# Rebalanced interleaving of row maxima, rope, second layer norm, stores and weight setup across the engines

A Trainium2 kernel in raw Bass, reviewed for correctness before it was run.

## The reference

~~~python
import numpy as np
import jax
import jax.numpy as jnp
def _softmax(x, axis=-1):
    return jax.nn.softmax(x, axis=axis)
def _gelu(x):
    return jax.nn.gelu(x, approximate=True)
def _silu(x):
    return jax.nn.silu(x)
def _sigmoid(x):
    return jax.nn.sigmoid(x)
def _layernorm(x, axis=-1, eps=1e-05):
    m = jnp.mean(x, axis=axis, keepdims=True)
    v = jnp.var(x, axis=axis, keepdims=True)
    return (x - m) / jnp.sqrt(v + eps)
def _scatter_add(tgt, idx, src, axis=0):
    return tgt.at[idx].add(src)
def _segment_sum(src, seg, n):
    return jax.ops.segment_sum(src, seg, n)
kernel_name = 'mk_seq_postln_d1_jaxref_r4_5eac0b'
def setup_inputs(seed: int=0):
    np.random.seed(seed)
    _w = jnp.asarray
    def _L0_attn_setup():
        import jax, jax.numpy as jnp
        import numpy as np
        D_MODEL = 256
        NUM_HEADS = 16
        D_K = 256
        D_V = 256
        D_IN = 256
        THETA = 10000.0
        B, S = (2, 512)
        def _rope(t, theta):
            hd = t.shape[-1]
            inv_freq = 1.0 / theta ** (jnp.arange(0, hd, 2, dtype=jnp.float32) / hd)
            pos = jnp.arange(t.shape[-2], dtype=jnp.float32)
            ang = pos[:, None] * inv_freq[None, :]
            cos, sin = (jnp.cos(ang), jnp.sin(ang))
            tp = t.reshape(t.shape[:-1] + (hd // 2, 2))
            t0, t1 = (tp[..., 0], tp[..., 1])
            out = jnp.stack([t0 * cos - t1 * sin, t0 * sin + t1 * cos], axis=-1)
            return out.reshape(t.shape)
        key = jax.random.key(seed)
        k1, k2, k3, k4, k5 = jax.random.split(key, 5)
        std_qkv = (2.0 / (D_IN + D_K)) ** 0.5
        std_o = (2.0 / (D_V + D_MODEL)) ** 0.5
        x = jax.random.normal(k1, (B, S, D_IN), jnp.float32)
        wq = jax.random.normal(k2, (D_IN, D_K), jnp.float32) * std_qkv
        wk = jax.random.normal(k3, (D_IN, D_K), jnp.float32) * std_qkv
        wv = jax.random.normal(k4, (D_IN, D_V), jnp.float32) * std_qkv
        wo = jax.random.normal(k5, (D_V, D_MODEL), jnp.float32) * std_o
        return {'x': x, 'wq': wq, 'wk': wk, 'wv': wv, 'wo': wo}
    _L0_attn_in = _L0_attn_setup()
    def _L0_ffn_setup():
        import jax, jax.numpy as jnp
        import numpy as np
        import math
        D_IN = 256
        FEATURES = (1024, 1024, 256)
        BATCH, SEQ = (8, 512)
        def _conn_dense(kernel_bool, x):
            w = jnp.where(kernel_bool, jnp.float32(1.0), jnp.float32(-1.0))
            return x @ w
        key = jax.random.key(seed)
        kx, kk0, kk1, kk2 = jax.random.split(key, 4)
        x = jax.random.normal(kx, (BATCH, SEQ, D_IN), dtype=jnp.float32)
        k0 = jax.random.randint(kk0, (2 * D_IN, FEATURES[0]), 0, 2).astype(jnp.bool_)
        k1 = jax.random.randint(kk1, (FEATURES[0], FEATURES[1]), 0, 2).astype(jnp.bool_)
        k2 = jax.random.randint(kk2, (FEATURES[1], FEATURES[2]), 0, 2).astype(jnp.bool_)
        s0 = jnp.asarray(1.0 / math.sqrt(2 * D_IN), dtype=jnp.float32)
        s1 = jnp.asarray(1.0 / math.sqrt(FEATURES[0]), dtype=jnp.float32)
        s2 = jnp.asarray(1.0 / math.sqrt(FEATURES[1]), dtype=jnp.float32)
        return {'x': x, 'k0': k0, 'k1': k1, 'k2': k2, 's0': s0, 's1': s1, 's2': s2}
    _L0_ffn_in = _L0_ffn_setup()
    _d = {'L0_attn_x': _L0_attn_in['x'], 'L0_attn_wq': _L0_attn_in['wq'], 'L0_attn_wk': _L0_attn_in['wk'], 'L0_attn_wv': _L0_attn_in['wv'], 'L0_attn_wo': _L0_attn_in['wo'], 'L0_ffn_k0': _L0_ffn_in['k0'], 'L0_ffn_k1': _L0_ffn_in['k1'], 'L0_ffn_k2': _L0_ffn_in['k2'], 'L0_ffn_s0': _L0_ffn_in['s0'], 'L0_ffn_s1': _L0_ffn_in['s1'], 'L0_ffn_s2': _L0_ffn_in['s2']}
    _x0 = _d['L0_attn_x']
    _d['L0_attn_x'] = jax.random.normal(jax.random.fold_in(jax.random.key(seed), 1), (8, 1024, 256), dtype=_x0.dtype)
    del _x0
    return _d
def reference(L0_attn_x, L0_attn_wq, L0_attn_wk, L0_attn_wv, L0_attn_wo, L0_ffn_k0, L0_ffn_k1, L0_ffn_k2, L0_ffn_s0, L0_ffn_s1, L0_ffn_s2):
    def _L0_attn_ref(x, wq, wk, wv, wo):
        import jax, jax.numpy as jnp
        import numpy as np
        D_MODEL = 256
        NUM_HEADS = 16
        D_K = 256
        D_V = 256
        D_IN = 256
        THETA = 10000.0
        B, S = (2, 512)
        def _rope(t, theta):
            hd = t.shape[-1]
            inv_freq = 1.0 / theta ** (jnp.arange(0, hd, 2, dtype=jnp.float32) / hd)
            pos = jnp.arange(t.shape[-2], dtype=jnp.float32)
            ang = pos[:, None] * inv_freq[None, :]
            cos, sin = (jnp.cos(ang), jnp.sin(ang))
            tp = t.reshape(t.shape[:-1] + (hd // 2, 2))
            t0, t1 = (tp[..., 0], tp[..., 1])
            out = jnp.stack([t0 * cos - t1 * sin, t0 * sin + t1 * cos], axis=-1)
            return out.reshape(t.shape)
        b, s, _ = x.shape
        hd = D_K // NUM_HEADS
        hdv = D_V // NUM_HEADS
        q = jnp.einsum('bsd,de->bse', x, wq).reshape(b, s, NUM_HEADS, hd).transpose(2, 0, 1, 3)
        k = jnp.einsum('bsd,de->bse', x, wk).reshape(b, s, NUM_HEADS, hd).transpose(2, 0, 1, 3)
        v = jnp.einsum('bsd,de->bse', x, wv).reshape(b, s, NUM_HEADS, hdv).transpose(2, 0, 1, 3)
        q = _rope(q, THETA)
        k = _rope(k, THETA)
        scale = 1.0 / jnp.sqrt(jnp.asarray(hd, jnp.float32))
        scores = jnp.einsum('hbqd,hbkd->hbqk', q, k) * scale
        causal = jnp.tril(jnp.ones((s, s), dtype=bool))
        scores = jnp.where(causal, scores, -jnp.inf)
        attn = jax.nn.softmax(scores, axis=-1)
        o = jnp.einsum('hbqk,hbkd->hbqd', attn, v)
        o = o.transpose(1, 2, 0, 3).reshape(b, s, D_V)
        return jnp.einsum('bsd,de->bse', o, wo)
    def _L0_ffn_ref(x, k0, k1, k2, s0, s1, s2):
        import jax, jax.numpy as jnp
        import numpy as np
        import math
        D_IN = 256
        FEATURES = (1024, 1024, 256)
        BATCH, SEQ = (8, 512)
        def _conn_dense(kernel_bool, x):
            w = jnp.where(kernel_bool, jnp.float32(1.0), jnp.float32(-1.0))
            return x @ w
        h = jnp.concatenate([x, -x], axis=-1)
        h = s0 * _conn_dense(k0, h)
        h = jax.nn.relu(h) * 2
        h = s1 * _conn_dense(k1, h)
        h = jax.nn.relu(h) * 2
        h = s2 * _conn_dense(k2, h)
        return h
    x = L0_attn_x
    x = _layernorm(x + _L0_attn_ref(x, L0_attn_wq, L0_attn_wk, L0_attn_wv, L0_attn_wo), axis=-1)
    x = _layernorm(x + _L0_ffn_ref(x, L0_ffn_k0, L0_ffn_k1, L0_ffn_k2, L0_ffn_s0, L0_ffn_s1, L0_ffn_s2), axis=-1)
    return x
_drawn_inputs = setup_inputs
def setup_inputs(seed=0):
    import zlib
    import numpy as np
    out = dict(_drawn_inputs(seed))
    spreads = {}
    factors = {}
    for name, (base, spread) in spreads.items():
        noise = np.random.default_rng([zlib.crc32(name.encode()), seed]).standard_normal(out[name].shape)
        drawn = base * np.exp(spread * noise) if base else spread * noise
        out[name] = jnp.asarray(drawn.astype(out[name].dtype))
    for name, factor in factors.items():
        out[name] = (out[name] * factor).astype(out[name].dtype)
    return out
~~~

## The kernel before

This version passed the check below.

Parts that the change does not touch are left out, as marked.

~~~python
from contextlib import ExitStack
import concourse.bass as bass
from concourse import mybir
import numpy as np
F32, BF16, F16, U8 = mybir.dt.float32, mybir.dt.bfloat16, mybir.dt.float16, mybir.dt.uint8
ALU, ACT, AX = mybir.AluOpType, mybir.ActivationFunctionType, mybir.AxisListType
P = 128
B, S, D = 8, 1024, 256
H, HD = 16, 16
T = S // P
F = 1024
HG = 4
G = H // HG
NC = D // P
BANK = 512
EPS = 1e-5
LOWEST = -3.0e38
SCALE = float(HD) ** -0.5
Q_PARTS = (0, 1, 2, 0, 1, 0)
K_PARTS = (0, 0, 0, 1, 1, 2)
KR = HD * len(Q_PARTS)
KM = KR + 3
W1_SCALE = 1.0 / 16
OUT_FACTOR = 2.0 * 2.0 * 2.0 / W1_SCALE
def spread(n, i, of):
    return n * (i + 1) // of - n * i // of
ST_UNITS = (
# ... lines 28 to 37 left out
NU = len(ST_UNITS)
DIAG = tuple(tuple(c for k, a, b, c in u if a == k * P) for u in ST_UNITS)
MASKED = tuple(u for u in range(NU) if DIAG[u])
MX_UNITS = (
    ((7, 0, 512, 0),),
    ((7, 512, 1024, 0),),
    ((6, 0, 512, 0),),
    ((6, 512, 896, 0), (0, 0, 128, 384)),
    ((5, 0, 512, 0),),
    ((5, 512, 768, 0), (1, 0, 256, 256)),
    ((4, 0, 512, 0),),
    ((3, 0, 512, 0),),
    ((2, 0, 384, 0), (4, 512, 640, 384)),
)
NMX = len(MX_UNITS)
TURN_LATER = 2
MX_ORDER = []
for g in range(G):
    for n in range(HG * NMX):
        MX_ORDER.append((g, n // NMX, n % NMX))
        if g > 0 and n == TURN_LATER - 1:
            MX_ORDER.append((g - 1, None, None))
MX_ORDER.append((G - 1, None, None))
MXB = len(MX_ORDER)
TURN_AT = [MX_ORDER.index((g, None, None)) for g in range(G)]
ROPE_BESIDE = (2, 1, 0, 2, 1, 0, 0, 0)
ROUND_AT = {10: (2, 0), 11: (2, 1), 14: (3, 0), 15: (3, 1)}
MX_BESIDE = ((2, 4, 5, 3, 4, 5, 5, 5, 1, 1, 1, 1), (5, 5, 5, 5, 5, 5, 5, 5, 1, 1, 1, 1))
MX_MLP = sum(map(sum, MX_BESIDE))
MX_FIRST = TURN_AT[0] + 9
OT_UNIT, XT_UNIT = 3, 6
def shares(total, weights):
    sums = [sum(weights[:i]) for i in range(len(weights) + 1)]
    return tuple(total * b // sums[-1] - total * a // sums[-1] for a, b in zip(sums, sums[1:]))
MX_AT = (shares(TURN_AT[2] - TURN_LATER + 1 - MX_MLP, (4, 3, 2, 2, 3, 4, 4, 4, 4, 4, 4))
         + shares(MXB - 2 - TURN_AT[2] + TURN_LATER, (4, 0, 4, 4, 0, 4, 4, 4, 4, 4, 0, 4, 4, 0)) + (0,) * (2 + NU))
MX_AT_FIRST = (shares(TURN_AT[1] + 1 - MX_FIRST, (4, 4, 4, 4, 4, 4, 4))
               + shares(MXB - 1 - TURN_AT[1] - 1, (4, 4) + (4, 4, 4, 0, 4, 4, 0, 4, 4) + (4, 4, 4, 0, 4, 4, 0))
               + (0,) * (2 + NU))
MX_ROPE_FIRST = (0, 0, 4, 0, 6, 0)
assert len(MX_AT) == len(MX_AT_FIRST) == G * NU
STACK_OF = (0, 1, 2, 0)
V_ROW = HD + 1
LAG = 2
RING = 3
def take(steps, n):
    if steps is not None:
        for _ in range(n):
            next(steps, None)
def first(b):
    return isinstance(b, int) and b == 0
def build(nc, x, wq, wk, wv, wo, k0, k1, k2, s0, s1, s2, cos, sin, ident, tri, out, scratch):
    with ExitStack() as ctx:
        def sb(name, shape, dt):
            return ctx.enter_context(nc.sbuf_tensor(name, shape, dt))
        def sem(name):
            return ctx.enter_context(nc.semaphore(name))
        psum = ctx.enter_context(nc.psum_tensor("psum", [P, 8, BANK], F32))
        w_qkv = sb("w_qkv", [P, NC, 3, D], F32)
        w_o = sb("w_o", [P, NC, D], F32)
        w0 = sb("w0", [P, NC, F], F16)
        w1 = sb("w1", [P, F // P, F], F16)
        w2 = sb("w2", [P, F // P, D], F16)
        cos_sb = sb("cos_sb", [P, S], F32)
        sin_sb = sb("sin_sb", [P, S], F32)
        id_sb = sb("id_sb", [P, P], F32)
        tri_sb = sb("tri_sb", [P, P], F32)
        s_in = sb("s_in", [P, 3], F32)
        s_sign = sb("s_sign", [P, 3], F32)
        s_abs = sb("s_abs", [P, 3], F32)
        s_prod = sb("s_prod", [P, 1], F32)
        factor = sb("factor", [P, 1], F32)
        minus_half = sb("minus_half", [P, T], F32)
        minus_one = sb("minus_one", [P, 1], F32)
        w1_scale = sb("w1_scale", [P, 1], F32)
        w1_bias = sb("w1_bias", [P, 1], F32)
        x_in = sb("x_in", [P, T, D], F32)
        x_res = sb("x_res", [P, T, D], F32)
# ... lines 116 to 129 left out
        k0_u8 = bits[:, 0:4 * F].rearrange("p (c n) -> p c n", c=4)
        k1_u8 = bits[:, 4 * F:12 * F].rearrange("p (c n) -> p c n", c=8)
        w0_diff = bits[:, 14 * F:18 * F].bitcast(F16).rearrange("p (c n) -> p c n", c=NC)
        k2_u8 = bits[:, 12 * F:14 * F].rearrange("p (c n) -> p c n", c=8)
        o_t = sb("o_t", [P, S], F32)
        attn = sb("attn", [P, T, D], F32)
# ... lines 136 to 194 left out
        NMASK = len(MASKED)
        def stacked_value(b, g):
            return b * 384 + 192 * (1 + (g == 3)) if STACK_OF[g] == 0 else b * 192 + 192
        block = ctx.enter_context(nc.Block())
        @block.sync
        def _(sp):
# ... lines 201 to 212 left out
            sp.dma_start(k0_u8, k0.rearrange("(c p) n -> p c n", p=P)).then_inc(w_in, 16)
            sp.dma_start(k1_u8, k1.rearrange("(c p) n -> p c n", p=P)).then_inc(w_in, 16)
            sp.dma_start(k2_u8, k2.rearrange("(c p) n -> p c n", p=P)).then_inc(w_in, 16)
            def store_parts(b, n):
                sp.wait_ge(parts_done, b * 4 + n + 1)
# ... lines 218 to 220 left out
            def stack(b, g):
# ... lines 222 to 228 left out
                for qk, st, parts_of in ((0, q_st, Q_PARTS), (1, k_st, K_PARTS)):
                    if row == 0:
                        sp.wait_ge(stored[qk], b * 32 + 16 * c + 16)
                        sp.sem_inc(sp_passed, 1)
                    for r in range(len(Q_PARTS)):
                        src = scratch[c, qk, parts_of[r], row:row + HG * HD, :].rearrange("(j d) n -> d j n", d=HD)
                        sp.dma_start(st[r * HD:(r + 1) * HD, buf, :, :], src).then_inc(stacked[buf], 16)
            def max_rows(b, g):
                sp.wait_ge(m_split, b * 4 + g + 1)
                sp.sem_inc(sp_passed, 1)
                for r in range(3):
                    sp.dma_start(q_st[KR + r:KR + r + 1, STACK_OF[g], :, :].rearrange("p j (t n) -> p (j t) n", n=P),
                                 m_parts[:, r, :]).then_inc(m_rows, 16)
            def load_x(nxt):
                sp.wait_ge(x_kept, nxt)
                sp.sem_inc(sp_passed, 1)
                sp.wait_ge(xt_mm, nxt * 2)
                sp.sem_inc(sp_passed, 1)
                sp.dma_start(x_in[:, :, :], x[nxt].rearrange("(t p) d -> p t d", p=P)).then_inc(x_loaded, 16)
            def store_out(f, c):
                sp.wait_ge(out_done, f * 8 + 4 * (c + 1))
                sp.sem_inc(sp_passed, 1)
                sp.dma_start(out[f, c * BANK:(c + 1) * BANK, :].rearrange("(t p) d -> p t d", p=P), y[:, :, :])\
                    .then_inc(out_stored, 16)
            def one(b, f, last=False):
                stack(b, 0)
                stack(b, 1)
                store_parts(b, 2)
                store_parts(b, 3)
                stack(b, 2)
                if not last:
                    load_x(b + 1)
                if f is not None:
                    store_out(f, 0)
                max_rows(b, 0)
                if f is not None:
                    store_out(f, 1)
                max_rows(b, 1)
                stack(b, 3)
                max_rows(b, 2)
                max_rows(b, 3)
                if not last:
                    store_parts(b + 1, 0)
                    store_parts(b + 1, 1)
            store_parts(0, 0)
            store_parts(0, 1)
            one(0, None)
            with sp.Fori(0, B - 2) as i:
                one(i + 1, i)
            one(B - 1, B - 2, last=True)
            store_out(B - 1, 0)
            store_out(B - 1, 1)
            sp.wait_ge(out_stored, B * 32 + 16)
        @block.tensor
        def _(pe):
            def turn(dst, src):
                return pe.matmul(dst, src, id_sb[:, :], start=True, stop=True, is_transpose=True,
                                 skip_group_check=True)
            def turn_x(b, h):
# ... lines 288 to 295 left out
            def project_v(b, h):
                if h:
                    pe.wait_ge(v_copied, b * 2 + 1)
                elif first(b):
                    pe.wait_ge(xt_copied, 2)
                else:
                    pe.wait_ge(exp_done, b * 72 - 1)
                for t in range(4 * h, 4 * h + 4):
# ... lines 304 to 308 left out
            def project_qk(b, n, h):
                bank = 6 if n == 3 else 4
                if h == 0:
                    if n == 0:
                        pe.wait_ge(xt_copied, b * 2 + 2)
                        if not first(b):
                            pe.wait_ge(mx_read, b * MXB)
                    elif n == 1:
                        pe.wait_ge(cos_done, b * 4 + 1)
                        if not first(b):
                            pe.wait_ge(normed, b * 4 - 1)
                    elif first(b):
                        pe.wait_ge(cos_done, 2)
                    else:
                        pe.wait_ge(res_done, b * T - (4 if n == 2 else 0))
                for c in range(NC):
                    mm = pe.matmul(psum[:, bank + h, :],
# ... lines 326 to 330 left out
            def turn_x1(f, h):
# ... lines 332 to 337 left out
                mm.then_inc(x1t_mm, 1)
            def mlp(f, k, steps=None):
                n = 0
                def bank():
# ... lines 342 to 384 left out
            def maxima(b):
                for e, (g, j, u) in enumerate(MX_ORDER):
# ... lines 387 to 389 left out
                    if j is None:
                        pe.wait_ge(mx_read, b * MXB + e - 1)
                        pe.wait_ge(m_found, b * 4 + g + 1)
                        turn(psum[:, 4 + e % 2, 0:P], m_col[:, :]).then_inc(mx_mm, 1)
# ... lines 394 to 397 left out
                    elif e >= 2:
                        pe.wait_ge(mx_read, b * MXB + e - 1)
                    for t, a, end, col in MX_UNITS[u]:
                        mm = pe.matmul(psum[:, 4 + e % 2, col:col + end - a],
# ... lines 402 to 421 left out
            def times_v(b, g, u):
# ... lines 423 to 427 left out
                if u in MASKED:
                    pe.wait_ge(mask_done, b * 4 * NMASK + NMASK * g + MASKED.index(u) + 1)
                pieces = ST_UNITS[u]
                (t, a, e, col) = pieces[0]
# ... lines 432 to 445 left out
            def turn_o(b, g):
# ... lines 447 to 450 left out
                mm.then_inc(ot_mm, 1)
            def attention(b, f, steps, last):
                taken = MX_MLP if f is not None else MX_FIRST
                for g in range(G):
                    for u in range(NU):
# ... lines 456 to 466 left out
                        if ot or xt:
                            scores_t(b, f, g, u, 1)
                            pe.wait_ge(mx_read, b * MXB + taken)
                            if g == G - 1 and not last:
                                pe.wait_ge(cos_done, (b + 1) * 4 + 1)
# ... lines 472 to 498 left out
            def out_project(b, f, last):
# ... lines 500 to 514 left out
                if not last:
                    pe.wait_ge(cos_done, (b + 1) * 4 + 2)
                pe.wait_ge(mx_read, b * MXB + MXB)
                pe.wait_ge(o_copied, b * 8 + 8)
                for t in range(T):
# ... lines 520 to 553 left out
            one(0, None)
            pe.wait_ge(weights_ready, 3)
            with pe.Fori(0, B - 2) as i:
                one(i + 1, i)
# ... lines 558 to 563 left out
        def _(act):
            def copy_xt(b, h):
                act.wait_ge(xt_mm, b * 2 + h + 1)
                act.activation(x_t[:, :, h * BANK:(h + 1) * BANK], psum[:, 4:6, :], ACT.Copy).then_inc(xt_copied, 1)
            def copy_v(b, h):
                act.wait_ge(v_mm, b * 2 + h + 1)
                act.activation(v_ones[:, 4 * h:4 * h + 4, :, 0:HD],
                               psum[:, 0:2, :].rearrange("p b (t h d) -> p (b t) h d", t=2, d=HD),
                               ACT.Copy).then_inc(v_copied, 1)
            def turn_x1(f):
                for h in range(2):
                    act.wait_ge(x1t_mm, f * 2 + h + 1)
                    act.activation(x1_hi[:, :, h * BANK:(h + 1) * BANK], psum[:, 2 * h:2 * h + 2, :], ACT.Copy)\
                        .then_inc(x1_hi_done, 1)
            def round_part(b, n, part):
                if part == 0:
                    act.wait_ge(stored[n % 2], b * 32 + 16)
                    act.wait_ge(turned_done, b * 4 + n + 1)
                    act.activation(parts[:, n % 2, 0, :], turned, ACT.Copy).then_inc(hi_done, 1)
                else:
                    act.wait_ge(rest_done, b * 4 + n + 1)
                    act.activation(parts[:, n % 2, 1, :], rest, ACT.Copy).then_inc(mid_done, 1)
            def mlp(f, k, b=None):
                for n in range(16):
                    if b is not None and n in ROUND_AT:
                        round_part(b, *ROUND_AT[n])
                    act.wait_ge(ff_mm, f * 40 + 20 * k + n + 1)
                    h = (h1 if n < 8 else h2)[0]
                    act.activation(h[:, n % 8, :], psum[:, n % 4, :], ACT.Relu).then_inc(h_hi, 1)
            def exps(b, g, u, h):
                act.wait_ge(st_mm, b * 72 + 18 * g + 2 * u + h + 1)
                U = NU * g + u
                if U >= RING and h == 0:
                    act.wait_ge(pv_done, b * 36 + U - RING + 1)
                act.activation(probs[:, U % RING, 2 * h:2 * h + 2, :], psum[:, 2 * h:2 * h + 2, :], ACT.Exp,
                               scale=SCALE).then_inc(exp_done, 1)
            def copy_o(b, g, h):
                act.wait_ge(pv_done, b * 36 + NU * g + (5 if h == 0 else NU))
                if g > 0:
                    act.wait_ge(ot_mm, b * 4 + g)
                act.activation(o_t[:, h * BANK:(h + 1) * BANK], psum[:, 6 + h, :], ACT.Copy).then_inc(o_copied, 1)
            def attention(b, last):
                for g in range(G):
                    for u in range(NU):
                        if u == LAG and g > 0:
                            copy_o(b, g - 1, 1)
                        exps(b, g, u, 0)
                        if u == XT_UNIT and g in (1, 2) and not last:
                            copy_xt(b + 1, g - 1)
                        exps(b, g, u, 1)
                        if u == NU - 1:
                            copy_o(b, g, 0)
                copy_o(b, G - 1, 1)
                if not last:
                    copy_v(b + 1, 0)
                    copy_v(b + 1, 1)
                for h in range(2):
                    act.wait_ge(at_mm, b * 2 + h + 1)
                    act.activation(attn_t[:, :, h * BANK:(h + 1) * BANK], psum[:, 2 - 2 * h:4 - 2 * h, :], ACT.Copy)\
                        .then_inc(at_copied, 1)
            def one(b, f, last=False):
                if f is not None:
                    turn_x1(f)
                    mlp(f, 0, b)
                    mlp(f, 1)
                else:
                    for n, part in ROUND_AT.values():
                        round_part(b, n, part)
                attention(b, last)
            for h in range(2):
                copy_xt(0, h)
            act.wait_ge(pool_ready, 1)
            for h in range(2):
                copy_v(0, h)
            act.wait_ge(setup_step, 8)
            act.activation(w1[:, :, :], k1_u8, ACT.Identity, scale=w1_scale[:, 0:1], bias=w1_bias[:, 0:1])\
                .then_inc(weights_ready, 1)
            act.activation(w2[:, :, :], k2_u8, ACT.Identity, scale=2.0, bias=minus_one[:, 0:1])\
                .then_inc(weights_ready, 1)
            act.activation(w0[:, :, :], w0_diff, ACT.Copy, scale=s_sign[:, 0:1]).then_inc(weights_ready, 1)
            act.wait_ge(weights_ready, 3)
            one(0, None)
            with act.Fori(0, B - 2) as i:
                one(i + 1, i)
            one(B - 1, B - 2, last=True)
            turn_x1(B - 1)
            mlp(B - 1, 0)
            mlp(B - 1, 1)
        @block.gpsimd
        def _(pool):
            pool.memset(v_all[:, :, :], 1.0).then_inc(pool_ready, 1)
            pool.wait_ge(pool_ready, 1)
            pool.memset(k_st[96:128, :, :, :], 1.0).then_inc(pool_ready, 1)
            def keep_x(b):
                pool.wait_ge(x_loaded, b * 16 + 16)
                if not first(b):
                    pool.wait_ge(res_done, b * T)
                pool.sem_inc(pool_passed, 1)
                pool.tensor_copy(x_res[:, :, :], x_in[:, :, :]).then_inc(x_kept, 1)
            def times_sin(b, n):
                pool.wait_ge(swap_done, b * 4 + n + 1)
                if n or not first(b):
                    pool.wait_ge(parts_done, b * 4 + n)
                pool.tensor_tensor(rest, swapped, sin_sb[:, :], ALU.mult).then_inc(sin_done, 1)
# ... lines 668 to 673 left out
                less(parts[:, n % 2, 2, :], rest, parts[:, n % 2, 1, :]).then_inc(parts_done, 1)
            def inv_std(done, eps_ready, n, dst, src, width):
                pool.wait_ge(eps_ready, n)
                pool.tensor_tensor(dst, src, minus_half[:, 0:width], ALU.pow).then_inc(done, 1)
            def masks(b, g, which=MASKED):
                for u in which:
                    pool.wait_ge(exp_done, b * 72 + 18 * g + 2 * u + 2)
                    pool.sem_inc(pool_passed, 1)
                    for col in DIAG[u]:
                        blk = probs[:, (NU * g + u) % RING, :, col:col + P]
                        op = pool.affine_select(out=blk, in_=blk, compare_op=ALU.is_ge, fill=0.0, base=0,
                                                pattern=[[0, HG], [1, P]], channel_multiplier=-1)
                    op.then_inc(mask_done, 1)
            def one(b, f, last=False):
                keep_x(b)
                times_sin(b, 2)
                split(b, 2)
                times_sin(b, 3)
                split(b, 3)
                if f is not None:
                    inv_std(rstd2_done, eps2_done, f * 2 + 1, rstd2[:, :], var_eps2[:, :], 4)
                masks(b, 0, MASKED[:2])
                if f is not None:
                    inv_std(rstd2_done, eps2_done, f * 2 + 2, rstd2[:, :], var_eps2[:, :], 4)
                masks(b, 0, MASKED[2:])
                for g in range(1, G - 1):
                    masks(b, g)
                masks(b, G - 1, MASKED[:1])
                if not last:
                    times_sin(b + 1, 0)
                masks(b, G - 1, MASKED[1:])
                if not last:
                    times_sin(b + 1, 1)
                for h in range(2):
                    inv_std(rstd_done, eps_done, b * 2 + h + 1, rstd[:, 4 * h:4 * h + 4], var_eps[:, 4 * h:4 * h + 4], 4)
            pool.wait_ge(pool_ready, 2)
            pool.wait_ge(ready, 1)
            pool.wait_ge(tables_in, 16 * 3)
            times_sin(0, 0)
            times_sin(0, 1)
            one(0, None)
            with pool.Fori(0, B - 2) as i:
                one(i + 1, i)
            one(B - 1, B - 2, last=True)
            inv_std(rstd2_done, eps2_done, (B - 1) * 2 + 1, rstd2[:, :], var_eps2[:, :], 4)
            inv_std(rstd2_done, eps2_done, (B - 1) * 2 + 2, rstd2[:, :], var_eps2[:, :], 4)
        @block.vector
        def _(dve):
            dumps = [0]
            SWAP = [i ^ 1 for i in range(32)]
            def rope(b, n):
                bank = 6 if n == 3 else 4
                ps = psum[:, bank:bank + 2, :].rearrange("p b n -> p (b n)")
                dve.wait_ge(qk_mm, b * 4 + n + 1)
                dve.sem_inc(dve_passed, 1)
                dve.stream_shuffle(swapped, ps, SWAP).then_inc(swap_done, 1)
                yield
                if n or not first(b):
                    dve.wait_ge(parts_done if n == 0 else rest_done, b * 4 + n)
                dve.tensor_tensor(turned, ps, cos_sb[:, :], ALU.mult).then_inc(cos_done, 1)
                yield
                dve.wait_ge(cos_done, b * 4 + n + 1)
                dve.wait_ge(sin_done, b * 4 + n + 1)
                dve.tensor_tensor(turned, turned, rest, ALU.add).then_inc(turned_done, 1)
                yield
                if n >= 2:
                    return
# ... lines 741 to 743 left out
                dve.tensor_copy(parts[:, n % 2, 0, :], turned).then_inc(hi_done, 1)
                yield
                dve.wait_ge(hi_done, b * 4 + n + 1)
                dve.tensor_tensor(rest, turned, parts[:, n % 2, 0, :], ALU.subtract).then_inc(rest_done, 1)
                yield
                dve.wait_ge(rest_done, b * 4 + n + 1)
                dve.tensor_copy(parts[:, n % 2, 1, :], rest).then_inc(mid_done, 1)
                yield
                dve.wait_ge(mid_done, b * 4 + n + 1)
                dve.tensor_tensor(parts[:, n % 2, 2, :], rest, parts[:, n % 2, 1, :], ALU.subtract)\
                    .then_inc(parts_done, 1)
                yield
            def turn_x1(f):
                for h in range(2):
                    dve.wait_ge(x1_hi_done, f * 2 + h + 1)
                    dve.tensor_tensor(x1_lo[:, :, h * BANK:(h + 1) * BANK], psum[:, 2 * h:2 * h + 2, :],
                                      x1_hi[:, :, h * BANK:(h + 1) * BANK], ALU.subtract).then_inc(x1_lo_done, 1)
            def mlp(f, k, late=None, steps=None, norm_of_before=None):
                def lo(n):
                    h = h1 if n < 8 else h2
                    dve.wait_ge(h_hi, f * 32 + 16 * k + n + 1)
                    dve.scalar_tensor_tensor(out=h[1][:, n % 8, :], in0=psum[:, n % 4, :], scalar=0.0,
                                             in1=h[0][:, n % 8, :], op0=ALU.max, op1=ALU.subtract)\
                        .then_inc(h_lo, 1)
                for n in range(8):
                    if n in (1, 2, 4) and k == 1:
                        take(norm_of_before, 1)
                    lo(n)
                for n in range(8):
                    if n:
                        lo(7 + n)
                    if k == 0:
                        take(late, ROPE_BESIDE[n])
                    take(steps, MX_BESIDE[k][n])
                lo(15)
                if k == 0:
                    dve.wait_ge(out_stored, f * 32 + 16)
                else:
                    dve.wait_ge(out_stored, f * 32 + 32)
                for t in range(4):
                    take(steps, MX_BESIDE[k][8 + t])
                    dve.wait_ge(ff_mm, f * 40 + 20 * k + 17 + t)
                    dve.scalar_tensor_tensor(out=y[:, t, :], in0=psum[:, t, 0:D], scalar=factor[:, 0:1],
                                             in1=x1[:, 4 * k + t, :], op0=ALU.mult, op1=ALU.add)\
                        .then_inc(y_done, 1)
            def norm2(f, k):
                for t in range(4):
                    dve.wait_ge(y_done, f * 8 + 4 * k + t + 1)
                    dve.bn_stats(stats2[:, t, :], y[:, t, :]).then_inc(stat2_done, 1)
                yield
                for t in range(4):
                    dve.wait_ge(stat2_done, f * 8 + 4 * k + t + 1)
                    dve.sem_inc(dve_passed, 1)
                    dve.bn_aggr(mean_var2[:, t, :], stats2[:, t, :]).then_inc(aggr2_done, 1)
                dve.wait_ge(aggr2_done, f * 8 + 4 * k + 4)
                dve.tensor_scalar(var_eps2[:, :], mean_var2[:, :, 1], EPS, None, ALU.add).then_inc(eps2_done, 1)
                yield
                dve.wait_ge(rstd2_done, f * 2 + k + 1)
                for t in range(4):
                    dve.tensor_scalar(y[:, t, :], y[:, t, :], mean_var2[:, t, 0:1], rstd2[:, t:t + 1],
                                      ALU.subtract, ALU.mult).then_inc(out_done, 1)
                yield
            def maxima(b):
                for e, (g, j, u) in enumerate(MX_ORDER):
                    if j is None:
                        split_maxima(b, g, e)
                        yield
                        continue
                    if j == u == 0 and (g >= 2 or not first(b)):
                        dve.wait_ge(m_found, b * 4 + g - 1)
                    dve.wait_ge(mx_mm, b * MXB + e + 1)
                    bank = 4 + e % 2
                    for t, a, end, col in MX_UNITS[u]:
                        diag = end == (t + 1) * P
                        wide = end - a - (P if diag else 0)
                        if wide:
                            op = dve.tensor_reduce(mx[:, g % 2, j, t, a // BANK:a // BANK + 1],
                                                   psum[:, bank, col:col + wide], AX.X, ALU.max)
                        if diag:
                            dumps[0] += 1
                            op = dve.tensor_tensor_reduce(dump[:, dumps[0] % 4, :],
                                                          psum[:, bank, col + wide:col + wide + P],
                                                          tri_sb[:, :], 1.0, LOWEST, ALU.add, ALU.max,
                                                          mx[:, g % 2, j, t, 2:3])
                    op.then_inc(mx_read, 1)
                    if (j, u) == (HG - 1, NMX - 1):
                        dve.wait_ge(mx_read, b * MXB + e + 1)
                        if g:
                            dve.wait_ge(mx_mm, b * MXB + TURN_AT[g - 1] + 1)
                        elif not first(b):
                            dve.wait_ge(mx_mm, b * MXB)
                        dve.tensor_reduce(m_col[:, 0:HG * T], mx[:, g % 2].rearrange("p j t a -> p (j t) a"), AX.X,
                                          ALU.max).then_inc(m_found, 1)
                    yield
            def split_maxima(b, g, e):
                mt = psum[0:HG * T, 4 + e % 2, 0:P]
                dve.wait_ge(mx_mm, b * MXB + e + 1)
                dve.wait_ge(m_rows, b * 192 + 48 * g)
                dve.tensor_scalar(m_parts[:, 0, :], mt, -1.0, None, ALU.mult).then_inc(m_hi, 1)
                dve.wait_ge(m_hi, b * 4 + g + 1)
                dve.scalar_tensor_tensor(out=m_rest[:, :], in0=mt, scalar=-1.0, in1=m_parts[:, 0, :],
                                         op0=ALU.mult, op1=ALU.subtract).then_inc(mx_read, 1)
                dve.wait_ge(mx_read, b * MXB + e + 1)
                dve.tensor_copy(m_parts[:, 1, :], m_rest[:, :]).then_inc(m_mid, 1)
                dve.wait_ge(m_mid, b * 4 + g + 1)
                dve.tensor_tensor(m_parts[:, 2, :], m_rest[:, :], m_parts[:, 1, :], ALU.subtract)\
                    .then_inc(m_split, 1)
            def normalise(b, g):
                q = 4 if g < G - 1 else 2
                o = psum[:, q:q + 2, :].rearrange("p b (t j d) -> p (b t) j d", t=4, j=HG)
                dve.wait_ge(ot_mm, b * 4 + g + 1)
                if g or not first(b):
                    dve.wait_ge(normed, b * 4 + g)
                dve.reciprocal(recip[:, :, :], o[:, :, :, HD]).then_inc(recip_done, 1)
                dve.wait_ge(recip_done, b * 4 + g + 1)
                if g == 0 and not first(b):
                    dve.wait_ge(at_mm, b * 2)
                dst = attn[:, :, HG * HD * g:HG * HD * (g + 1)].rearrange("p t (j d) -> p t j d", j=HG)
                dve.tensor_tensor(dst, o[:, :, :, 0:HD],
                                  recip[:, :, :].unsqueeze(3).to_broadcast([P, T, HG, HD]), ALU.mult)\
                    .then_inc(normed, 1)
            def attention(b, f, steps, last):
                second_norm = norm2(f, 1) if f is not None else None
                for g in range(G - 1):
                    for u in range(NU):
                        take(steps, (MX_AT if f is not None else MX_AT_FIRST)[NU * g + u])
                        if g > 0 or u >= 2:
                            take(second_norm, 1)
                        if u == OT_UNIT and g > 0:
                            normalise(b, g - 1)
                        if g == G - 2 and u == XT_UNIT + 1:
                            take(steps, 1)
                ahead = None if last else rope(b + 1, 0)
                take(ahead, 5)
                normalise(b, G - 2)
                if not last:
                    run(ahead)
                    run(rope(b + 1, 1))
                normalise(b, G - 1)
            def norm1(b):
                for h in range(2):
                    tiles = range(4 * h, 4 * h + 4)
                    for t in tiles:
                        dve.wait_ge(wo_mm, b * T + t // 2 * 2 + 2)
                        if t == 0:
                            dve.wait_ge(x_kept, b + 1)
                            if not first(b):
                                dve.wait_ge(y_done, b * 8)
                                dve.wait_ge(x1t_mm, b * 2)
# ... lines 893 to 912 left out
            def chain(*gens):
                for gen in gens:
                    yield from gen
            def one(b, f, last=False):
                late, steps = chain(rope(b, 2), rope(b, 3)), maxima(b)
                if f is not None:
                    turn_x1(f)
                    mlp(f, 0, late, steps)
                    mlp(f, 1, None, steps, norm2(f, 0))
                else:
                    for n in MX_ROPE_FIRST:
                        take(late, 1)
                        take(steps, n)
                    take(steps, MX_FIRST - sum(MX_ROPE_FIRST))
                attention(b, f, steps, last)
                norm1(b)
            dve.memset(m_col[:, :], 0.0)
            dve.memset(minus_half[:, :], -0.5)
            dve.memset(minus_one[:, :], -1.0)
            dve.memset(mx[:, :, :, :, :], LOWEST).then_inc(ready, 1)
            dve.wait_ge(tables_in, 16 * 3)
# ... lines 934 to 936 left out
            dve.tensor_tensor(w0_diff, k0_u8[:, 0:2, :], k0_u8[:, 2:4, :], ALU.subtract)\
                .then_inc(setup_step, 1)
            dve.tensor_scalar(s_sign[:, :], s_in[:, :], 0.0, 2.0, ALU.is_ge, ALU.mult).then_inc(setup_step, 1)
            dve.wait_ge(setup_step, 2)
            dve.tensor_scalar(s_sign[:, :], s_sign[:, :], -1.0, None, ALU.add).then_inc(setup_step, 1)
            dve.wait_ge(setup_step, 3)
            dve.tensor_scalar(w1_scale[:, :], s_sign[:, 1:2], 2.0 * W1_SCALE, None, ALU.mult).then_inc(setup_step, 1)
            dve.tensor_scalar(w1_bias[:, :], s_sign[:, 1:2], -W1_SCALE, None, ALU.mult).then_inc(setup_step, 1)
            dve.tensor_tensor(s_abs[:, :], s_in[:, :], s_sign[:, :], ALU.mult).then_inc(setup_step, 1)
            dve.wait_ge(setup_step, 6)
            dve.tensor_tensor(s_prod[:, :], s_abs[:, 0:1], s_abs[:, 1:2], ALU.mult).then_inc(setup_step, 1)
            dve.wait_ge(setup_step, 7)
            dve.scalar_tensor_tensor(out=factor[:, :], in0=s_prod[:, :], scalar=OUT_FACTOR, in1=s_in[:, 2:3],
                                     op0=ALU.mult, op1=ALU.mult).then_inc(setup_step, 1)
            one(0, None)
            with dve.Fori(0, B - 2) as i:
# ... lines 953 to 958 left out
NAMES = ("x", "wq", "wk", "wv", "wo", "k0", "k1", "k2", "s0", "s1", "s2")
# ... lines 960 to 966 left out
def kernel(L0_attn_x, L0_attn_wq, L0_attn_wk, L0_attn_wv, L0_attn_wo, L0_ffn_k0, L0_ffn_k1, L0_ffn_k2,
# ... lines 968 to 990 left out
    ins = [nc.dram_tensor(f"in_{n}", a.shape, mybir.dt.from_np(a.dtype), kind="ExternalInput").ap()
           for n, a in arrays.items()]
    out = nc.dram_tensor("out", (B, S, D), F32, kind="ExternalOutput").ap()
    scratch = nc.dram_tensor("scratch", (2, 2, 3, P, S), BF16).ap()
# ... lines 995 to 998 left out
~~~

## The change

The change evens out the Vector engine's work. During the MLP, single row-maximum steps are now interleaved with single rope or layer-norm steps instead of being issued in blocks, and `norm2` yields after each tile so that it can be spread. The maxima tables are re-cut to 33 + 43 steps beside the MLP, with the rest in attention. The SP queue sends max rows ahead of the output stores, the Pool handles three masks before the second inverse deviation, and the Scalar engine builds the MLP weights after the first batch's rounding work.

~~~diff
--- before.py
+++ after.py
@@ -61,17 +61,19 @@
 MXB = len(MX_ORDER)
 TURN_AT = [MX_ORDER.index((g, None, None)) for g in range(G)]
 ROPE_BESIDE = (2, 1, 0, 2, 1, 0, 0, 0)
 ROUND_AT = {10: (2, 0), 11: (2, 1), 14: (3, 0), 15: (3, 1)}
-MX_BESIDE = ((2, 4, 5, 3, 4, 5, 5, 5, 1, 1, 1, 1), (5, 5, 5, 5, 5, 5, 5, 5, 1, 1, 1, 1))
+MX_BESIDE = ((2, 4, 4, 3, 4, 4, 4, 4, 1, 1, 1, 1), (5, 5, 5, 5, 5, 5, 5, 5, 1, 1, 1, 0))
+NORM_BESIDE = (2, 2, 1, 2, 2, 0, 0, 0)
+NORM_AT = (0, 0, 2, 2, 1, 2, 2)
 MX_MLP = sum(map(sum, MX_BESIDE))
 MX_FIRST = TURN_AT[0] + 9
 OT_UNIT, XT_UNIT = 3, 6
 def shares(total, weights):
     sums = [sum(weights[:i]) for i in range(len(weights) + 1)]
     return tuple(total * b // sums[-1] - total * a // sums[-1] for a, b in zip(sums, sums[1:]))
-MX_AT = (shares(TURN_AT[2] - TURN_LATER + 1 - MX_MLP, (4, 3, 2, 2, 3, 4, 4, 4, 4, 4, 4))
-         + shares(MXB - 2 - TURN_AT[2] + TURN_LATER, (4, 0, 4, 4, 0, 4, 4, 4, 4, 4, 0, 4, 4, 0)) + (0,) * (2 + NU))
+MX_AT = (shares(TURN_AT[2] - TURN_LATER + 1 - MX_MLP, (4, 3, 3, 3, 3, 3, 3, 4, 4, 4, 4, 4))
+         + shares(MXB - 2 - TURN_AT[2] + TURN_LATER, (0, 4, 4, 0, 4, 4, 4, 4, 4, 0, 4, 4, 0)) + (0,) * (2 + NU))
 MX_AT_FIRST = (shares(TURN_AT[1] + 1 - MX_FIRST, (4, 4, 4, 4, 4, 4, 4))
                + shares(MXB - 1 - TURN_AT[1] - 1, (4, 4) + (4, 4, 4, 0, 4, 4, 0, 4, 4) + (4, 4, 4, 0, 4, 4, 0))
                + (0,) * (2 + NU))
 MX_ROPE_FIRST = (0, 0, 4, 0, 6, 0)
@@ -257,14 +259,14 @@
                 store_parts(b, 3)
                 stack(b, 2)
                 if not last:
                     load_x(b + 1)
+                max_rows(b, 0)
                 if f is not None:
                     store_out(f, 0)
-                max_rows(b, 0)
+                max_rows(b, 1)
                 if f is not None:
                     store_out(f, 1)
-                max_rows(b, 1)
                 stack(b, 3)
                 max_rows(b, 2)
                 max_rows(b, 3)
                 if not last:
@@ -620,29 +622,31 @@
                 for h in range(2):
                     act.wait_ge(at_mm, b * 2 + h + 1)
                     act.activation(attn_t[:, :, h * BANK:(h + 1) * BANK], psum[:, 2 - 2 * h:4 - 2 * h, :], ACT.Copy)\
                         .then_inc(at_copied, 1)
+            def mlp_weights():
+                act.wait_ge(setup_step, 8)
+                act.activation(w1[:, :, :], k1_u8, ACT.Identity, scale=w1_scale[:, 0:1], bias=w1_bias[:, 0:1])\
+                    .then_inc(weights_ready, 1)
+                act.activation(w2[:, :, :], k2_u8, ACT.Identity, scale=2.0, bias=minus_one[:, 0:1])\
+                    .then_inc(weights_ready, 1)
+                act.activation(w0[:, :, :], w0_diff, ACT.Copy, scale=s_sign[:, 0:1]).then_inc(weights_ready, 1)
+                act.wait_ge(weights_ready, 3)
             def one(b, f, last=False):
                 if f is not None:
                     turn_x1(f)
                     mlp(f, 0, b)
                     mlp(f, 1)
                 else:
                     for n, part in ROUND_AT.values():
                         round_part(b, n, part)
+                    mlp_weights()
                 attention(b, last)
             for h in range(2):
                 copy_xt(0, h)
             act.wait_ge(pool_ready, 1)
             for h in range(2):
                 copy_v(0, h)
-            act.wait_ge(setup_step, 8)
-            act.activation(w1[:, :, :], k1_u8, ACT.Identity, scale=w1_scale[:, 0:1], bias=w1_bias[:, 0:1])\
-                .then_inc(weights_ready, 1)
-            act.activation(w2[:, :, :], k2_u8, ACT.Identity, scale=2.0, bias=minus_one[:, 0:1])\
-                .then_inc(weights_ready, 1)
-            act.activation(w0[:, :, :], w0_diff, ACT.Copy, scale=s_sign[:, 0:1]).then_inc(weights_ready, 1)
-            act.wait_ge(weights_ready, 3)
             one(0, None)
             with act.Fori(0, B - 2) as i:
                 one(i + 1, i)
             one(B - 1, B - 2, last=True)
@@ -691,12 +695,12 @@
                 times_sin(b, 3)
                 split(b, 3)
                 if f is not None:
                     inv_std(rstd2_done, eps2_done, f * 2 + 1, rstd2[:, :], var_eps2[:, :], 4)
-                masks(b, 0, MASKED[:2])
+                masks(b, 0, MASKED[:3])
                 if f is not None:
                     inv_std(rstd2_done, eps2_done, f * 2 + 2, rstd2[:, :], var_eps2[:, :], 4)
-                masks(b, 0, MASKED[2:])
+                masks(b, 0, MASKED[3:])
                 for g in range(1, G - 1):
                     masks(b, g)
                 masks(b, G - 1, MASKED[:1])
                 if not last:
@@ -765,17 +769,16 @@
                     dve.scalar_tensor_tensor(out=h[1][:, n % 8, :], in0=psum[:, n % 4, :], scalar=0.0,
                                              in1=h[0][:, n % 8, :], op0=ALU.max, op1=ALU.subtract)\
                         .then_inc(h_lo, 1)
                 for n in range(8):
-                    if n in (1, 2, 4) and k == 1:
-                        take(norm_of_before, 1)
                     lo(n)
                 for n in range(8):
                     if n:
                         lo(7 + n)
-                    if k == 0:
-                        take(late, ROPE_BESIDE[n])
-                    take(steps, MX_BESIDE[k][n])
+                    others, count = (late, ROPE_BESIDE[n]) if k == 0 else (norm_of_before, NORM_BESIDE[n])
+                    for i in range(max(MX_BESIDE[k][n], 1)):
+                        take(steps, min(MX_BESIDE[k][n], 1))
+                        take(others, spread(count, i, max(MX_BESIDE[k][n], 1)))
                 lo(15)
                 if k == 0:
                     dve.wait_ge(out_stored, f * 32 + 16)
                 else:
@@ -789,21 +792,22 @@
             def norm2(f, k):
                 for t in range(4):
                     dve.wait_ge(y_done, f * 8 + 4 * k + t + 1)
                     dve.bn_stats(stats2[:, t, :], y[:, t, :]).then_inc(stat2_done, 1)
-                yield
+                    yield
                 for t in range(4):
                     dve.wait_ge(stat2_done, f * 8 + 4 * k + t + 1)
                     dve.sem_inc(dve_passed, 1)
                     dve.bn_aggr(mean_var2[:, t, :], stats2[:, t, :]).then_inc(aggr2_done, 1)
                 dve.wait_ge(aggr2_done, f * 8 + 4 * k + 4)
                 dve.tensor_scalar(var_eps2[:, :], mean_var2[:, :, 1], EPS, None, ALU.add).then_inc(eps2_done, 1)
                 yield
-                dve.wait_ge(rstd2_done, f * 2 + k + 1)
                 for t in range(4):
+                    if t == 0:
+                        dve.wait_ge(rstd2_done, f * 2 + k + 1)
                     dve.tensor_scalar(y[:, t, :], y[:, t, :], mean_var2[:, t, 0:1], rstd2[:, t:t + 1],
                                       ALU.subtract, ALU.mult).then_inc(out_done, 1)
-                yield
+                    yield
             def maxima(b):
                 for e, (g, j, u) in enumerate(MX_ORDER):
                     if j is None:
                         split_maxima(b, g, e)
@@ -866,10 +870,10 @@
                 second_norm = norm2(f, 1) if f is not None else None
                 for g in range(G - 1):
                     for u in range(NU):
                         take(steps, (MX_AT if f is not None else MX_AT_FIRST)[NU * g + u])
-                        if g > 0 or u >= 2:
-                            take(second_norm, 1)
+                        if g == 0 and u < len(NORM_AT):
+                            take(second_norm, NORM_AT[u])
                         if u == OT_UNIT and g > 0:
                             normalise(b, g - 1)
                         if g == G - 2 and u == XT_UNIT + 1:
                             take(steps, 1)
~~~

## The check

The check is the build for the chip, then a run in the instruction-level simulator with its race detector on. The run must end, and the outputs must be finite and agree with the reference within bounds. The ways it can end:

A. it passes
B. a data race: two accesses to the same memory (SBUF, PSUM or DRAM) that nothing orders, a PSUM bank conflict among them
C. a semaphore race: a wait that different increments can meet, or an increment or clear that is not ordered with a wait and can change what the wait sees
D. deadlock or hang: instructions wait on each other for ever, whether the build finds the cycle, the simulator stops, or the run times out
E. NaN or inf turns up in an output or on the way
F. wrong values: finite, but they differ from the reference by more than the check allows
G. a read of memory that was never written or still holds another tile's data, or an access out of bounds
H. the build refuses the kernel: no space, an operand or instruction that the hardware rules do not allow, or a check of the builder such as low-precision accumulation
I. the chip stops the program with an error

## The review, before the run

**Step counts.** `TURN_AT` is [38, 75, 112, 147] and `MXB` is 148. `MX_BESIDE` now sums to 33 + 43, so `MX_MLP` = 76. `MX_AT` gives 35 + 36 steps, and the extra `take(steps, 1)` makes 148. Its length is 12 + 13 + 2 + 9 = 36, so the assert holds. The zeros stay at positions 12, 15, 21 and 24, where banks 4 and 5 serve `turn_o` and `turn_x`. Safe.

**norm2.** It now has 4 + 1 + 4 = 9 yields. `NORM_BESIDE` and `NORM_AT` both sum to 9, so `out_done` still gains 4 per half. Safe.

**SP order.** `max_rows(b, 0)` needs step 38, taken at n = 1 of `mlp(f, 1)`. That precedes the Vector engine's wait for `out_stored` at `f * 32 + 32`. `max_rows(b, 1)` needs step 75, the last step beside the MLP. `store_out(f, 1)` completes its input at attention unit 6, before group 3's first maximum at position 11. The `m_rows` waits (48 per group) still follow the order of issue. No cycle here.

**Pool.** `inv_std` for the second half now waits on three masks. `copy_o` shows that queries 0–511 finish in five units, so the third masked unit is at most unit 4. The Vector engine blocks on `rstd2_done` only at unit 5, after serving the maxima of units 0–5. Safe.

**Scalar engine.** `mlp_weights()` still precedes `attention(0)`, and the Tensor engine waits for `weights_ready` 3 before its loop. What `bits` might alias is not shown, but every user after attention is ordered behind the exps. Probably safe.

**The MLP interleave, k = 0.** This place deserves the least trust. The old code ran `take(late, ROPE_BESIDE[n])` and then `take(steps, MX_BESIDE[k][n])`. At n = 0 the two rope pieces, the shuffle and `dve.tensor_tensor(turned, ps, cos_sb[:, :], ALU.mult)`, came before any maximum. The new loop does `take(steps, min(MX_BESIDE[k][n], 1))` first. With `MX_BESIDE[0][0]` = 2 and `ROPE_BESIDE[0]` = 2 the order becomes: step 0, shuffle, step 1, cosine product.

Banks decide whether that is allowed:
- `project_qk(b, 2, h)` writes banks 4 and 5 (`bank = 6 if n == 3 else 4`). For later batches it waits only on `res_done`, so it follows the previous batch's output projection.
- `rope(b, 2)` reads `psum[:, 4:6]` twice, and its last read increments `cos_done` to `b * 4 + 3`.
- Maximum 0 is a matmul into `psum[:, 4 + e % 2, ...]`, which is bank 4.

The Tensor engine may therefore not issue maximum 0 until `cos_done` reaches `b * 4 + 3`. The lines just before `elif e >= 2:` are left out, but that branch exempts steps 0 and 1 from `mx_read`, so the guard must stand there. The old order fits such a guard, and so does `MX_ROPE_FIRST`, whose first steps come after three rope pieces.

Trace b = 1, f = 0. After `lo(0..7)` the Vector engine enters `maxima(1)` at e = 0 and waits on `mx_mm` for `b * MXB + 1` = 149. The Tensor engine waits on `cos_done` for 7. The count is still 6, because rope n = 2 sits behind the blocked Vector instruction. Each waits for the other. `lo` involves no rope, and no other engine increments `cos_done`.

Without a guard, the matmul would overwrite Q data not yet read, which would be a race; the previous version passed, so this is unlikely. Batch 0 escapes because its path still takes `late` first.

For k = 1 the same loop is harmless, because `norm2` does not use banks 4 and 5.

**Numerics.** No arithmetic changes.

Chances: A 6%, B 4%, C 1%, D 86%, E 0.5%, F 1%, G 0.5%, H 0.5%, I 0.5%.

Forecast: D.

## The result

The version deadlocked.

~~~text
DeadlockException: Deadlock detected!
simulate(): machine quiescent with 13 timeline(s) still parked — deadlock:
  core 0 I-1700: parked on DeviceAcquire { device: Engine { engine: PE, component: WAIT_STAGE }, role: OTHER, parts: DeviceParts { mask: 65535, mode: 0 } }
  core 0 I-1700: parked on SemWait { wait: SyncWait { sync_type: semaphore, id: 114, ant_name: Some("cos_done"), wait_mode: sem_ge_reg, wait_value: None, wait_reg: Some("PE_tmp_1697") }, receive_overhead_ns: 29 }
  core 0 I-1702: parked on DeviceAcquire { device: Engine { engine: PE, component: WAIT_STAGE }, role: OTHER, parts: DeviceParts { mask: 65535, mode: 0 } }
  core 0 I-1703: parked on DeviceAcquire { device: Engine { engine: PE, component: WAIT_STAGE }, role: OTHER, parts: DeviceParts { mask: 65535, mode: 0 } }
  core 0 I-1705: parked on DeviceAcquire { device: Engine { engine: PE, component: WAIT_STAGE }, role: OTHER, parts: DeviceParts { mask: 65535, mode: 0 } }
  core 0 I-222: parked on SemWait { wait: SyncWait { sync_type: semaphore, id: 120, ant_name: Some("parts_done"), wait_mode: sem_ge_reg, wait_value: None, wait_reg: Some("SP_tmp_219") }, receive_overhead_ns: 0 }
  core 0 I-6242: parked on SemWait { wait: SyncWait { sync_type: semaphore, id: 153, ant_name: Some("ff_mm"), wait_mode: sem_ge_reg, wait_value: None, wait_reg: Some("Activation_tmp_6239") }, receive_overhead_ns: 8 }
  core 0 I-6244: parked on DeviceAcquire { device: Engine { engine: Activation, component: WAIT_STAGE }, role: OTHER, parts: DeviceParts { mask: 65535, mode: 0 } }
  core 0 I-7288: parked on SemWait { wait: SyncWait { sync_type: semaphore, id: 113, ant_name: Some("swap_done"), wait_mode: sem_ge_reg, wait_value: None, wait_reg: Some("Pool_tmp_7284") }, receive_overhead_ns: 8 }
  core 0 I-8289: parked on SemWait { wait: SyncWait { sync_type: semaphore, id: 126, ant_name: Some("mx_mm"), wait_mode: sem_ge_reg, wait_value: None, wait_reg: Some("DVE_tmp_8286") }, receive_overhead_ns: 7 }
  core 0 I-8291: parked on DeviceAcquire { device: Engine { engine: DVE, component: WAIT_STAGE }, role: OTHER, parts: DeviceParts { mask: 65535, mode: 0 } }
  Core 0: DVE waits for PE, PE waits for DVE.
  The program has branches, so an instruction said to be still to come may never run.
  Core 0: DVE is stuck at I-8289 (TensorReduce, kernel.py:824): mx_mm (Sem126) is 148 and must be >= 149. PE I-1700 (Matmult, kernel.py:403) would add 1, but PE is stuck at it; 295 more instructions would add to it.
[cut]
~~~

## The repair

A later version passed the same check. Against the failing version:

~~~diff
--- before.py
+++ after.py
@@ -56,19 +56,19 @@
     for n in range(HG * NMX):
         MX_ORDER.append((g, n // NMX, n % NMX))
         if g > 0 and n == TURN_LATER - 1:
             MX_ORDER.append((g - 1, None, None))
 MX_ORDER.append((G - 1, None, None))
 MXB = len(MX_ORDER)
 TURN_AT = [MX_ORDER.index((g, None, None)) for g in range(G)]
 ROPE_BESIDE = (2, 1, 0, 2, 1, 0, 0, 0)
 ROUND_AT = {10: (2, 0), 11: (2, 1), 14: (3, 0), 15: (3, 1)}
-MX_BESIDE = ((2, 4, 4, 3, 4, 4, 4, 4, 1, 1, 1, 1), (5, 5, 5, 5, 5, 5, 5, 5, 1, 1, 1, 0))
+MX_BESIDE = ((0, 4, 5, 3, 4, 4, 5, 4, 1, 1, 1, 1), (5, 5, 5, 5, 5, 5, 5, 5, 1, 1, 1, 0))
 NORM_BESIDE = (2, 2, 1, 2, 2, 0, 0, 0)
 NORM_AT = (0, 0, 2, 2, 1, 2, 2)
 MX_MLP = sum(map(sum, MX_BESIDE))
 MX_FIRST = TURN_AT[0] + 9
 OT_UNIT, XT_UNIT = 3, 6
 def shares(total, weights):
     sums = [sum(weights[:i]) for i in range(len(weights) + 1)]
     return tuple(total * b // sums[-1] - total * a // sums[-1] for a, b in zip(sums, sums[1:]))
 MX_AT = (shares(TURN_AT[2] - TURN_LATER + 1 - MX_MLP, (4, 3, 3, 3, 3, 3, 3, 4, 4, 4, 4, 4))
@@ -770,20 +770,20 @@
                                              in1=h[0][:, n % 8, :], op0=ALU.max, op1=ALU.subtract)\
                         .then_inc(h_lo, 1)
                 for n in range(8):
                     lo(n)
                 for n in range(8):
                     if n:
                         lo(7 + n)
                     others, count = (late, ROPE_BESIDE[n]) if k == 0 else (norm_of_before, NORM_BESIDE[n])
                     for i in range(max(MX_BESIDE[k][n], 1)):
+                        take(others, spread(count, i, max(MX_BESIDE[k][n], 1)))
                         take(steps, min(MX_BESIDE[k][n], 1))
-                        take(others, spread(count, i, max(MX_BESIDE[k][n], 1)))
                 lo(15)
                 if k == 0:
                     dve.wait_ge(out_stored, f * 32 + 16)
                 else:
                     dve.wait_ge(out_stored, f * 32 + 32)
                 for t in range(4):
                     take(steps, MX_BESIDE[k][8 + t])
                     dve.wait_ge(ff_mm, f * 40 + 20 * k + 17 + t)
                     dve.scalar_tensor_tensor(out=y[:, t, :], in0=psum[:, t, 0:D], scalar=factor[:, 0:1],
~~~

## Which parts matter

Each of these was run through the same check:

- only the part of the repair at lines 65 to 65 (from `MX_BESIDE = ((2, 4, 4, 3, 4, 4, 4, 4, 1, 1, 1, 1), (5, 5, 5, 5, 5, 5, `) of the failing version: passed the check
- only the part of the repair at lines 779 to 780 (from `take(steps, min(MX_BESIDE[k][n], 1))`) of the failing version: deadlocked, as before

## Why

**The lines.** The fault lies in the new inner loop of `mlp`, which runs `take(steps, min(MX_BESIDE[k][n], 1))` before `take(others, spread(count, i, max(MX_BESIDE[k][n], 1)))`, together with the first entry, 2, of `MX_BESIDE[0]`. At k = 0, n = 0 both `MX_BESIDE[0][0]` and `ROPE_BESIDE[0]` are 2, and `spread(2, 0, 2)` and `spread(2, 1, 2)` are each 1. The Vector engine's order there is therefore maximum 0, shuffle, maximum 1, cosine product. The old code issued both rope pieces first.

**Code order.** In the Vector stream, the reduction of maximum 0 with its wait on `mx_mm` stands before `dve.tensor_tensor(turned, ps, cos_sb[:, :], ALU.mult).then_inc(cos_done, 1)` of `rope(b, 2)`. In the Tensor stream, the matmul of maximum 0 waits on `cos_done` and only then adds to `mx_mm`. That matmul writes bank 4, which `rope(b, 2)` still has to read.

**The numbers.** Batch 0 takes the `MX_ROPE_FIRST` path, with three rope pieces before its first maximum, and completes `MXB` = 148 increments of `mx_mm`. The wait for 149 is b·148 + e + 1 with b = 1 and e = 0, so it is the first maximum of the first loop trip. By then `cos_done` is 6: four products of batch 0, plus `rope(1, 0)` and `rope(1, 1)` from `attention(0)`. The seventh comes from `rope(1, 2)`.

**Who waits for whom.** The Vector engine is stuck at I-8289 for an increment that Tensor I-1700 would give. I-1700 is parked on `cos_done`, whose next increment lies behind I-8289. The Pool's park on `swap_done` fits, because the shuffle of `rope(1, 2)` is also behind it.

**The value awaited.** It sits in a register and is not printed, and the guard's source line is left out. It must exceed 6, since I-1700 was parked. It cannot exceed 7, because with the line-65 repair alone maximum 0 is taken after the seventh product and long before the eighth, and that version passed. So it is b·4 + 3 = 7.

**The repair.** The table change is the cure. With a first entry of 0, the loop runs once at n = 0, takes no maximum, and takes `spread(2, 0, 1)` = 2 rope pieces. The cosine product is issued before maximum 0 at n = 1, so the cycle is gone from the program. It is not a silencing of the check, since the waits no longer form the cycle; alone it passed. The two steps removed reappear at n = 2 and n = 6, so the row still sums to 33 and `MX_MLP` stays 76.

The swap of the two `take` lines alone deadlocked. The order becomes shuffle, maximum 0, cosine product, maximum 1, and maximum 0 still blocks. Beside the table change the swap has no effect at n = 0 and is not needed for the check; whether it helps timing is not shown.

**Unrelated.** The reordered stores, the masks, `mlp_weights`, the yields in `norm2`, `NORM_AT` and `MX_AT` stay untouched in the version that passes.

## On a chip

Yes: the two in-order streams wait on each other's semaphore, so the program would hang on a chip as well. This rests on the code, on the park on `cos_done` in the tool message, and on two pages of the Trainium skill: "PSUM — Partial Sum Buffer", which says the Vector queue is strict FIFO, and "Debugging Trainium Hangs", which names unsatisfiable semaphore waits as a usual cause. No chip run is shown.

## The review in hindsight

The review was right in letter, place and numbers. The deciding step was to expand the new loop at n = 0 into its four issued pieces ("step 0, shuffle, step 1, cosine product") and then ask which PSUM bank maximum 0 overwrites.

It inferred the guard on `cos_done` from the `project_qk` banks, the `e >= 2` branch and the old order, because the guard's own line is left out. The tool message confirmed the 149 it had counted and the park on `cos_done`. The runs of the repair's parts agree with its threshold of 7.

It also cleared the k = 1 use of the same loop and the reordered stores, masks and weight setup. All of these remain unchanged in the run with the line-65 repair alone, which passed; the later version also swaps the two `take` lines, at k = 1 as well. No real flaw stands out.

## What to carry to other kernels

When two work streams on one in-order engine are re-interleaved, write out the first issued pieces of the new order with the real table values. For each wait, check that the increments its producer needs are not behind that wait on the same engine. A first piece of the other stream may not be enough: here the shuffle ahead of maximum 0 still deadlocked, because the last read of the bank, the cosine product, was the piece needed. Trace the first loop trip as well as the unrolled first batch, since the two may take different paths.
